# A change to a kernel

A Trainium2 kernel in raw Bass. Each change is traced through the code before it is run; then its result is given, and at the end why.

## The inputs

From the reference program:

~~~python
kernel_name = 'mk_seq_preln_d1_jaxref_r2_5c68e9'
_drawn_inputs = setup_inputs
def setup_inputs(seed: int=0):
    np.random.seed(seed)
    _w = jnp.asarray
    def _L0_attn_setup():
        import jax, jax.numpy as jnp
        import numpy as np
        import math
        B, N, E, D = (4, 4096, 512, 64)
        key = jax.random.key(seed)
        kx, kq, kk, kv, ko = jax.random.split(key, 5)
        x = jax.random.normal(kx, (B, N, E), dtype=jnp.float32)
        wq = jnp.sign(jax.random.normal(kq, (D, E), dtype=jnp.float32)) / math.sqrt(E)
        wk = jnp.sign(jax.random.normal(kk, (D, E), dtype=jnp.float32)) / math.sqrt(E)
        wv = jnp.sign(jax.random.normal(kv, (D, E), dtype=jnp.float32)) / math.sqrt(E)
        wo = jnp.sign(jax.random.normal(ko, (E, D), dtype=jnp.float32)) / math.sqrt(D)
        return {'x': x, 'wq': wq, 'wk': wk, 'wv': wv, 'wo': wo}
    _L0_attn_in = _L0_attn_setup()
    def _L0_ffn_setup():
        import jax, jax.numpy as jnp
        import numpy as np
        EPS = 1e-06
        SINKHORN_ITERS = 8
        def _sinkhorn(logits, num_iters=SINKHORN_ITERS, eps=EPS):
            t = jnp.log(jnp.clip(logits, eps, None))
            for _ in range(num_iters):
                t = t - jax.nn.logsumexp(t, axis=-2, keepdims=True)
                t = t - jax.nn.logsumexp(t, axis=-1, keepdims=True)
            return jnp.exp(t)
        key = jax.random.key(seed)
        k1, k2, k3 = jax.random.split(key, 3)
        b, n, d, e, h = (4, 2048, 512, 8, 1)
        x = jax.random.normal(k1, (b, n, d), dtype=jnp.float32)
        gate_w = jax.random.normal(k2, (h, d, e), dtype=jnp.float32) * d ** (-0.5)
        experts = jax.random.normal(k3, (e, d, d), dtype=jnp.float32) * d ** (-0.5)
        return {'x': x, 'gate_w': gate_w, 'experts': experts}
    _L0_ffn_in = _L0_ffn_setup()
    _d = {'L0_attn_x': _L0_attn_in['x'], 'L0_attn_wq': _L0_attn_in['wq'], 'L0_attn_wk': _L0_attn_in['wk'], 'L0_attn_wv': _L0_attn_in['wv'], 'L0_attn_wo': _L0_attn_in['wo'], 'L0_ffn_gate_w': _L0_ffn_in['gate_w'], 'L0_ffn_experts': _L0_ffn_in['experts']}
    _x0 = _d['L0_attn_x']
    _d['L0_attn_x'] = jax.random.normal(jax.random.fold_in(jax.random.key(seed), 1), (8, 4096, 512), dtype=_x0.dtype)
    del _x0
    return _d
def setup_inputs(seed=0):
    import zlib
    import numpy as np
    out = dict(_drawn_inputs(seed))
    spreads = {}
    factors = {'L0_ffn_gate_w': 32.529, 'L0_ffn_experts': 31.91}
    for name, (base, spread) in spreads.items():
        noise = np.random.default_rng([zlib.crc32(name.encode()), seed]).standard_normal(out[name].shape)
        drawn = base * np.exp(spread * noise) if base else spread * noise
        out[name] = jnp.asarray(drawn.astype(out[name].dtype))
    for name, factor in factors.items():
        out[name] = (out[name] * factor).astype(out[name].dtype)
    return out
~~~

## The kernel

This version passes the check below. Parts that the changes do not touch are left out, as marked.

~~~python
from contextlib import ExitStack
def linear_attention_moe_kernel(nc, x, wq, wk, wv, wo, gate_w, experts, out):
    import concourse.bass as bass
    from concourse import mybir
    F32, F16, I32 = mybir.dt.float32, mybir.dt.float16, mybir.dt.int32
    ALU, ACT, AX = mybir.AluOpType, mybir.ActivationFunctionType, mybir.AxisListType
    P = 128
    B, N, E = x.shape
    D = wq.shape[0]
    X = experts.shape[0]
    CH = E // P
    TB = N // P
    K = B * TB
    GT = 4
    NPAIR = K // 2
    PB = TB // 2
    LAG = PB + 2
    RING = PB + 8
    CAP = N // X
    LN_EPS, CLIP_EPS, ITERS = 1e-5, 1e-6, 8
    OUT_SCALE = (3.0 / D) ** 0.5
    SY, SW, SQ, SGATE, SLOG, SX = 64.0, 256.0, 64.0, 16.0, 1.0 / 16, 16.0
    NC = 3 * D + X
    NA2 = X + 1
    QKV0 = NA2 + X
    LW = 2 * (NA2 + X)
    RB = 6
    AHEAD = 8
    TILES = -(-(K + X) // (RB * AHEAD)) * RB * AHEAD
    TABLE = TILES + AHEAD
    WIN = CAP // P + 1
    WX = WIN * X
    HT = TB // 2
    ROUNDS, SB = ITERS, 4
    BITS, BB = 30, 6
    SLOPE = 4.0
    NA = HT * P // 2
    EMPTY = float(1 << 20)
    ctx = ExitStack()
    with ctx:
        def sb(name, shape, dt):
            return ctx.enter_context(nc.sbuf_tensor(name, shape, dt))
        def pb(name, shape, dt):
            return ctx.enter_context(nc.psum_tensor(name, shape, dt))
        def sem(name):
            return ctx.enter_context(nc.semaphore(name))
        big = sb("big", [P, RING * 2 * E], F32)
        xr = big[:, :].rearrange("p (l t e) -> p l t e", l=RING, t=2)
        HE = X * CH * E // 2
# ... lines 50 to 58 left out
        y_w = sb("y_pair", [P, GT * E], F32)
        y_hi = y_w[:, 0:GT * E // 2].bitcast(F16).rearrange("p (i e) -> p i e", i=GT)
        y_lo = y_w[:, GT * E // 2:].bitcast(F16).rearrange("p (i e) -> p i e", i=GT)
        qkv = sb("qkv", [P, 2, 2, 3, 2, D], F16)
        w_hi = sb("w_hi", [P, CH, NC + X], F16)
        w_lo = sb("w_lo", [P, CH, NC + X], F16)
        woT = sb("woT", [P, E + NA2], F32)
        en = sb("en", [P, 2, D], F32)
        en_half = sb("en_half", [P, D], F32)
        g_hi = sb("g_hi", [P, 2, E + NA2], F16)
        g_lo = sb("g_lo", [P, 2, E + NA2], F16)
        ident = sb("ident", [P, P], F32)
        ident16 = sb("ident16", [P, P], F16)
        zero16 = sb("zero16", [P, P], F16)
        nid16 = sb("nid16", [P, P], F16)
        stats = sb("stats", [P, 2, GT, 6], F32)
        mv = sb("mv", [P, 2, GT, 2], F32)
        mvx = sb("mvx", [P, K, 2], F32)
        ssq1 = sb("ssq1", [P, K], F32)
        squares = sb("squares", [P, GT, E], F16)
        vpe = sb("vpe", [P, GT], F32)
        rstd = sb("rstd", [P, GT], F32)
        rs = sb("rs", [P, 2, 2], F32)
        nm = sb("nm", [P, 2, 2], F32)
        vpx = sb("vpx", [P, 2, 2], F32)
        nmr = sb("nmr", [P, 2, GT], F32)
        mhalf = sb("mhalf", [P, GT], F32)
        eps_s = sb("eps_s", [P, 1], F32)
        eps_1 = sb("eps_1", [P, 1], F32)
        LG = max((NPAIR + LAG) * LW + 2 * X, (2 * P + 6 * WX) * HT // 2)
        lg = sb("lg", [P, LG], F32)
        lgp = lg[:, 0:(NPAIR + LAG) * LW].rearrange("p (s c) -> p s c", c=LW)
        bank = [pb(f"bank{i}", [P, 512], F32) for i in range(2)]
        q_banks = pb("q_banks", [P, 3 * 512], F32)
        bank += [q_banks[:, i * 512:(i + 1) * 512] for i in range(3)]
        bank += [pb(f"bank{i}", [P, 512], F32) for i in range(5, 8)]
        p_xT, p_qkv, p_out, p_en, p_qT = bank[0:2], bank[2:4], bank[4:6], bank[6], bank[7]
        p_qT16 = p_qT[:, 0:P].bitcast(F16)
        sd = big[:, 8 * E:]
        wall = sd[0:D, 0:3 * E].rearrange("p (m e) -> p m e", m=3)
        wod = sd[:, 3 * E:4 * E].rearrange("p (c r d) -> p c r d", c=CH, r=2)
        gw = sd[:, 4 * E:4 * E + CH * X].rearrange("p (c j) -> p c j", c=CH)
        gwc = sd[:, 5 * E:5 * E + CH * X].rearrange("p (c j) -> p c j", c=CH)
        inv_e = sb("inv_e", [P, P], F32)
        BX, KX = B * X, K * X
        gates = sb("gates", [P, KX], F32)
        work_a = sb("work_a", [P, KX], F32)
        work_b, work_c = qT_w[:, 0:KX], qT_w[:, KX:2 * KX]
        g_halves = gates[:, :].rearrange("p (b h t j) -> p h t b j", b=B, h=2, t=HT)
        g_order = work_a[:, :].rearrange("p (t h b j) -> p t h b j", t=HT, h=2, b=B)
        gT = y_w[0:2 * BX, 0:HT * P]
        sd0 = sb("sd0", [P, K], F32)
        r1 = sb("r1", [P, K], F32)
        y0_w = y0[:, :, :].rearrange("p i e -> p (i e)")
        row, row_r = y0_w[:, 0:K], y0_w[:, K:2 * K]
        pos_i, lo_i, hi_i = (y0_w[:, (2 + i) * K:(3 + i) * K].bitcast(I32) for i in range(3))
        m_max, lo16, hi16 = (y0_w[:, 5 * K + i * K // 2:5 * K + (i + 1) * K // 2].bitcast(F16) for i in range(3))
        var1 = y0_w[:, 7 * K:8 * K]
# ... lines 117 to 148 left out
        before = sb("before", [P, P], F32)
# ... lines 150 to 193 left out
        s_y = sem("y_done")
        s_T = sem("y_transposed")
        s_hi = sem("y_high_part_done")
        s_lo = sem("y_rest_done")
        s_qkv = sem("qkv_done")
        s_ql = sem("qkv_rest_done")
# ... lines 200 to 257 left out
            def __init__(self, eng, sem):
                self.eng, self.sem, self.n = eng, sem, 0
            def __call__(self, ins, rounds=0):
                self.n += 1
                ins.then_inc(self.sem, 1)
                self.eng.wait_ge(self.sem, rounds + self.n)
                self.eng.nop(nofuse=True)
        def by_tile(a):
            return a.rearrange("p (b t j) -> p b t j", b=B, j=X)
        def to_tiles(a):
            return a.rearrange("p (b j) -> p b j", b=B).unsqueeze(2).to_broadcast([P, B, TB, X])
# ... lines 269 to 276 left out
            def load(q):
                sp.dma_start(xr[:, q % RING], x_v[q // PB, q % PB]).then_inc(s_ld[q % 4], 16)
            def stored(m):
                sp.wait_ge(s_st[m % 2], (m // 2 + 1) * 16)
# ... lines 281 to 304 left out
        def _(pool):
            count = [0]
            def link(ins, others=0):
                count[0] += 1 + others
                ins.then_inc(s_pool, 1)
                pool.wait_ge(s_pool, count[0])
            nc.gpsimd.memset(mhalf[:, :], -0.5)
            nc.gpsimd.memset(zero16[:, :], 0.0)
            nc.gpsimd.memset(inv_e[:, :], 1.0 / E)
            nc.gpsimd.memset(ident16[:, :], 0.0)
            nc.gpsimd.memset(nid16[:, :], 0.0)
            link(nc.gpsimd.memset(ident[:, :], 0.0))
            for m, v in ((ident, 1.0), (ident16, 1.0), (nid16, -1.0 / SX)):
                pool.affine_select(out=m[:, :], in_=m[:, :], compare_op=ALU.not_equal, fill=v, base=0,
                                   pattern=[[-1, P]], channel_multiplier=1).then_inc(s_const, 1)
            def normalise(q):
                h = q % 2
                v, m, r = vpx[:, h], nm[:, h], rs[:, h]
                pool.wait_ge(s_mv, 2 * q + 2)
                nc.gpsimd.tensor_scalar(v, mvx[:, 2 * q:2 * q + 2, 1], LN_EPS, SY ** -2, ALU.add, ALU.mult).then_inc(s_pool, 1)
                link(nc.gpsimd.tensor_scalar(m, mvx[:, 2 * q:2 * q + 2, 0], -1.0, None, ALU.mult), 1)
                link(nc.gpsimd.tensor_tensor(r, v, mhalf[:, 0:2], ALU.pow))
                for i in range(2):
                    k = 2 * q + i
                    if k >= 4:
                        pool.wait_ge(s_T, k - 3)
                    nc.gpsimd.tensor_scalar(y0[:, k % 4], xr[:, q % RING, i], m[:, i:i + 1], r[:, i:i + 1],
                                            ALU.add, ALU.mult).then_inc(s_y, 1)
                nc.gpsimd.tensor_tensor(sd0[:, 2 * q:2 * q + 2], v, r, ALU.mult).then_inc(s_sd, 1)
            nc.gpsimd.memset(one1[:, :], 1.0)
            nc.gpsimd.memset(eps_s[:, :], LN_EPS * SY ** -2)
            nc.gpsimd.memset(eps_1[:, :], LN_EPS)
            nc.gpsimd.memset(ones1[:, :], 1.0)
            I = dict(allow_small_or_imprecise_dtypes=True)
            nc.gpsimd.iota(win_x[:, :], [[P * WIN, X]], base=0, channel_multiplier=0, **I)
            nc.gpsimd.iota(iota_t[:, :], [[1, TABLE]], base=0, channel_multiplier=0, **I)
            nc.gpsimd.iota(iota_c[:, :, :], [[1, WX], [0, HT]], base=0, channel_multiplier=0, **I)
            nc.gpsimd.iota(tok_a[:, :], [[P, B]], base=0, channel_multiplier=1, **I)
            nc.gpsimd.iota(tok_b[:, :], [[1, TB]], base=1, channel_multiplier=0, **I)
            nc.gpsimd.iota(win_f[:, :], [[-WIN, X]], base=0, channel_multiplier=1, **I)
            for r in range(BITS):
                nc.gpsimd.memset(bits_f[:, r:r + 1], float(1 << (BITS - 1 - r)))
                nc.gpsimd.memset(bits_2f[:, r:r + 1], float((1 << (BITS - 1 - r)) | (1 << (BITS - 1 - r)) // 2))
            nc.gpsimd.memset(bits_f[:, BITS:BITS + 1], 0.0)
            nc.gpsimd.memset(mask_a[:, :], 1.0)
            nc.gpsimd.memset(mask_b[:, :], 1.0)
            nc.gpsimd.memset(pair[:, :], 0.0)
            nc.gpsimd.memset(quarter[:, :], 1.0 / SLOPE)
            nc.gpsimd.memset(before[:, :], 1.0).then_inc(s_const2, 1)
            pool.wait_ge(s_const2, 1)
            pool.affine_select(out=before[:, :], in_=before[:, :], compare_op=ALU.is_gt, fill=0.0, base=0,
# ... lines 356 to 393 left out
            def scatter(i):
                pool.indirect_dma_start(rows, bass.IndirectOffsetOnAxis(ap=idx_s[:, i:i + 1], axis=0), yo[:, i], None,
                                        bounds_check=B * N - 1, oob_is_err=False).then_inc(s_sc[i], 16)
# ... lines 397 to 402 left out
            def gather(j):
                pool.indirect_dma_start(xg[:, j], None, rows,
                                        bass.IndirectOffsetOnAxis(ap=idx_g[:, j:j + 1], axis=0),
                                        bounds_check=B * N - 1, oob_is_err=False).then_inc(s_ga[j], 16)
# ... lines 407 to 424 left out
                                pool.nop()
                            pool.nop()
                with pool.Else():
                    pool.nop()
                pool.nop()
            for i in range(4):
                pool.wait_ge(s_sc[i], nq * 16 + 16)
                pool.nop(nofuse=True)
            for j in range(AHEAD):
                pool.wait_ge(s_ga[j], (nq + (1 - j // 4)) // 2 * 16 + 16)
                pool.nop(nofuse=True)
        @block.scalar
        def _(act):
            for h in range(2):
                act.wait_ge(s_setup_pe, h + 1)
                for c in range(2):
                    ins = nc.scalar.activation(w_hi[:, 2 * h + c, X:NC], bank[h][:, c * 3 * D:(c + 1) * 3 * D],
                                               ACT.Copy, scale=SW)
                ins.then_inc(s_setup_a, 1)
            nc.scalar.activation(w_hi[:, :, NC:NC + X], gw, ACT.Copy, scale=SGATE)
            nc.scalar.activation(w_hi[:, :, 0:X], gw, ACT.Copy, scale=SGATE).then_inc(s_setup_a, 1)
            act.wait_ge(s_setup_pe, 3)
            nc.scalar.activation(woT[:, 0:E], bank[2][:, :], ACT.Copy).then_inc(s_setup_a, 1)
            act.wait_ge(s_setup_pe, 5)
            nc.scalar.activation(woT[:, E:E + NA2], bank[4][:, 0:NA2], ACT.Copy).then_inc(s_setup_a, 1)
            def high(q, i):
                k = 2 * q + i
                act.wait_ge(s_T, k + 1)
                nc.scalar.activation(y_hi[:, k % 4], p_xT[i][:, :], ACT.Copy).then_inc(s_hi, 1)
            def square(m, i):
                k = 2 * m + i
                act.wait_ge(s_x1, k + 1)
                if k >= 4:
                    act.wait_ge(s_sq, k - 3)
                nc.scalar.activation(squares[:, k % 4], xr[:, m % RING, i], ACT.Square, bias=mvx[:, k, 0:1], scale=-1.0,
                                     accum_out=ssq1[:, k:k + 1]).then_inc(s_sq, 1)
            def qkv_high(s):
                act.wait_ge(s_qkv, s + 1)
                nc.scalar.activation(qkv[:, s % 2, :, :, 0, :].rearrange("p t m d -> p (t m) d"),
                                     p_qkv[s % 2][:, QKV0:QKV0 + 6 * D].rearrange("p (m d) -> p m d", m=6),
                                     ACT.Copy, scale=SQ / (SY * SW))
            def logits(s, a1, a2):
                act.wait_ge(s_qkv, s + 1)
                first, w = (0, NA2 + X) if a1 and a2 else (NA2, X) if a1 else (0, NA2)
                step = (QKV0 + 6 * D if a1 else NA2 + 2 * NC) - first
                src = q_banks[:, (s % 2) * 512 + first:(s % 2) * 512 + first + 2 * step]
                place = s * LW + first
                gap = w if a1 else NA2 + 2 * X
                dst = lg[:, place:place + 2 * gap]
                nc.scalar.activation(dst.rearrange("p (i c) -> p i c", i=2)[:, :, 0:w],
                                     src.rearrange("p (i c) -> p i c", i=2)[:, :, 0:w], ACT.Copy).then_inc(s_lg, 1)
            def g_high(b, s):
                act.wait_ge(s_g, b + 1)
                nc.scalar.activation(g_hi[:, b % 2, E:E + NA2], p_qkv[(s + 1) % 2][:, 0:NA2], ACT.Copy,
                                     scale=OUT_SCALE * SLOG / (SQ * SQ)).then_inc(s_gh, 1)
                nc.scalar.activation(g_hi[:, b % 2, 0:E], p_out[0][:, :], ACT.Copy, scale=OUT_SCALE / (SQ * SQ)).then_inc(s_gh, 1)
            def copy_qT(s):
                act.wait_ge(s_qt, s + 1)
                nc.scalar.activation(qT[:, s % RING].rearrange("p t n -> p (t n)"), p_qT16, ACT.Copy).then_inc(s_qc, 1)
            high(0, 0)
            high(0, 1)
            for s in range(NPAIR + LAG):
                m = s - LAG
                a1, a2 = s < NPAIR, m >= 0
                if s + 1 < NPAIR:
                    high(s + 1, 0)
                if a2:
                    square(m, 0)
                if a1:
                    qkv_high(s)
                logits(s, a1, a2)
                if s % PB == 1 and PB < s <= NPAIR + 1:
                    g_high(s // PB - 1, s)
                if s + 1 < NPAIR:
                    high(s + 1, 1)
                if 0 < s <= NPAIR:
                    copy_qT(s - 1)
                if a2:
                    square(m, 1)
            act.wait_ge(s_var1, 1)
            nc.scalar.activation(var1, var1, ACT.Sqrt, bias=eps_1[:, :]).then_inc(s_sd1, 1)
            def expert_high(j):
                act.wait_ge(s_ex[j % 4], 16 * (j // 4 + 1))
                nc.scalar.activation(e_hi[:, j], e_f[:, j % 4], ACT.Copy, scale=SX).then_inc(s_eh, 1)
            def expert_rest(j):
                for c in range(CH):
                    act.wait_ge(s_ep, j * CH + c + 1)
                    nc.scalar.activation(e_lo[:, j, c], bank[6 + c % 2][:, :], ACT.Copy, scale=SX).then_inc(s_el, 1)
            expert_high(0)
            expert_high(1)
            for j in range(X - 1):
                expert_rest(j)
                if j + 2 < X:
                    expert_high(j + 2)
            act.wait_ge(s_gates, 1)
            for q in range(4):
                for h in range(2):
                    t = slice(q * HT // 4, (q + 1) * HT // 4)
                    ins = nc.scalar.activation(g_order[:, t, h], g_halves[:, h, t], ACT.Copy)
                ins.then_inc(s_go, 1)
            for q in range(4):
                act.wait_ge(s_gt, q + 1)
                w = HT * P // 4
                nc.scalar.activation(gT[:, q * w:(q + 1) * w], bank[1 + q][0:2 * BX, 0:w], ACT.Copy).then_inc(s_gc, 1)
            act.wait_ge(s_gc, 4)
            junk_a = qT_w[0:2 * BX, KX:KX + NA // 2].bitcast(F16)
# ... lines 531 to 538 left out
            with act.Fori(0, B) as b:
                for h in range(2):
                    act.wait_ge(s_eq, b * 2 + h + 1)
                    act.wait_ge(s_list, b * 2 + h + 1)
                    act.nop(nofuse=True)
                    nc.scalar.activation(oh_w[:, h, 0], eq_w[:, h], ACT.Copy, scale=tok_a[:, bass.ds(b, 1)]).then_inc(s_ea, 1)
                act.wait_ge(s_list, b * 2 + 4)
                act.nop(nofuse=True)
                nc.scalar.activation(win_list[0:2 * WX, bass.ds(b, 1)], bank[1][0:2 * WX, 0:P], ACT.Copy).then_inc(s_wl, 1)
            act.wait_ge(s_table, 3)
            nq = act.value_load(nq_i[0:1, 0:1], min_val=1, max_val=TILES // 4)
            def row_high(i, n):
                act.wait_ge(s_fT, n + 1)
                nc.scalar.activation(y_hi[:, i], p_xT[i % 2][:, :], ACT.Copy).then_inc(s_fhi, 1)
            def row_sd(i, n):
                act.wait_ge(s_fmv, n + 1)
                act.nop(nofuse=True)
                nc.scalar.activation(vpe[:, i:i + 1], mv[:, 0, i, 1:2], ACT.Sqrt, bias=eps_s[:, :],
                                     scale=SY ** -2).then_inc(s_fsd, 1)
            def row_y(i, j, n):
                act.wait_ge(s_frs, n + 1)
                act.nop(nofuse=True)
                nc.scalar.activation(y0[:, i], xg[:, j], ACT.Identity, bias=nmr[:, 0, i:i + 1],
                                     scale=rstd[:, i:i + 1]).then_inc(s_fy, 1)
            nc.scalar.activation(idx_g[:, :], table[:, 0:AHEAD], ACT.Copy).then_inc(s_idx, 1)
            row_sd(0, 0)
            row_sd(1, 1)
# ... lines 566 to 572 left out
            with act.Fori(0, TILES // (AHEAD * RB)) as block_of_rounds:
                with act.If(block_of_rounds * (2 * RB) < nq):
                    with act.Fori(0, RB) as r_in_block:
                        r = block_of_rounds * RB + r_in_block
                        for h in range(2):
                            with act.If(r * 2 + h < nq):
                                for i in range(4):
# ... lines 580 to 586 left out
                                    act.nop(nofuse=True)
                                    nc.scalar.activation(idx_g[:, j:j + 1], table[:, bass.ds(n + AHEAD, 1)], ACT.Copy)
                                    nc.scalar.activation(idx_s[:, i:i + 1], table[:, bass.ds(n, 1)], ACT.Copy).then_inc(s_idx, 1)
                            with act.Else():
                                act.nop()
# ... lines 592 to 594 left out
                act.nop()
        @block.vector
        def _(dve):
            for h in range(2):
                dve.wait_ge(s_setup_a, h + 1)
                for c in range(2):
                    ins = nc.vector.scalar_tensor_tensor(
                        w_lo[:, 2 * h + c, X:NC], bank[h][:, c * 3 * D:(c + 1) * 3 * D], SW,
                        w_hi[:, 2 * h + c, X:NC], ALU.mult, ALU.subtract)
                ins.then_inc(s_setup_v, 1)
            dve.wait_ge(s_setup_a, 3)
            for f in (0, NC):
                nc.vector.scalar_tensor_tensor(w_lo[:, :, f:f + X], gw, SGATE, w_hi[:, :, f:f + X],
                                               ALU.mult, ALU.subtract)
            dve.wait_ge(s_setup_pe, 4)
            nc.vector.tensor_tensor(gwc, gw, bank[3][:, 0:X].unsqueeze(1).to_broadcast([P, CH, X]),
                                    ALU.subtract).then_inc(s_setup_v, 1)
            def x_stats(q, i):
                k = 2 * q + i
                if i == 0:
                    dve.wait_ge(s_ld[q % 4], (q // 4 + 1) * 16)
                nc.vector.bn_stats(stats[:, q % 2, i], xr[:, q % RING, i]).then_inc(s_bn, 1)
            def x_moments(q):
                for i in range(2):
                    dve.wait_ge(s_bn, 2 * q + i + 1)
                    nc.vector.bn_aggr(mvx[:, 2 * q + i], stats[:, q % 2, i]).then_inc(s_mv, 1)
            def rest(q, i):
                k = 2 * q + i
                dve.wait_ge(s_hi, k + 1)
                nc.vector.tensor_tensor(y_lo[:, k % 4], p_xT[i][:, :], y_hi[:, k % 4], ALU.subtract).then_inc(s_lo, 1)
            def qkv_rest(s):
                dve.wait_ge(s_lg, s + 1)
                nc.vector.scalar_tensor_tensor(qkv[:, s % 2, :, :, 1, :].rearrange("p t m d -> p (t m) d"),
                                               p_qkv[s % 2][:, QKV0:QKV0 + 6 * D].rearrange("p (m d) -> p m d", m=6),
                                               SQ / (SY * SW), qkv[:, s % 2, :, :, 0, :].rearrange("p t m d -> p (t m) d"),
                                               ALU.mult, ALU.subtract).then_inc(s_ql, 1)
            def add(m, i):
                dve.wait_ge(s_o, 2 * m + i + 1)
                nc.vector.scalar_tensor_tensor(xr[:, m % RING, i], p_out[i][:, :], 1.0 / SQ, xr[:, m % RING, i],
                                               ALU.mult, ALU.add).then_inc(s_x1, 1)
            def energy(b):
                dve.wait_ge(s_en, b + 1)
                nc.vector.tensor_copy(en_half[:, :], p_en[:, 0:D]).then_inc(s_half, 1)
                dve.wait_ge(s_half, b + 1)
                nc.vector.tensor_tensor(en[:, :, :], p_en[:, D:2 * D].unsqueeze(1).to_broadcast([P, 2, D]),
                                        en_half[:, :].unsqueeze(1).to_broadcast([P, 2, D]), ALU.add).then_inc(s_ec, 1)
            def g_rest(b, s):
                dve.wait_ge(s_gh, 2 * b + 1)
                nc.vector.scalar_tensor_tensor(g_lo[:, b % 2, E:E + NA2], p_qkv[(s + 1) % 2][:, 0:NA2],
                                               OUT_SCALE * SLOG / (SQ * SQ), g_hi[:, b % 2, E:E + NA2],
                                               ALU.mult, ALU.subtract).then_inc(s_g9, 1)
                dve.wait_ge(s_gh, 2 * b + 2)
                nc.vector.scalar_tensor_tensor(g_lo[:, b % 2, 0:E], p_out[0][:, :], OUT_SCALE / (SQ * SQ),
                                               g_hi[:, b % 2, 0:E], ALU.mult, ALU.subtract).then_inc(s_gl, 1)
            for q in range(3):
                for i in range(2):
                    x_stats(q, i)
                x_moments(q)
            rest(0, 0)
            rest(0, 1)
            for s in range(NPAIR + LAG):
                m = s - LAG
                g_step = s % PB == 1 and PB < s <= NPAIR + 1
                if g_step:
                    energy(s // PB - 1)
                if m >= 0:
                    add(m, 0)
                if s + 1 < NPAIR:
                    rest(s + 1, 0)
                if s + 3 < NPAIR:
                    x_stats(s + 3, 0)
                if m >= 0:
                    add(m, 1)
                if s < NPAIR:
                    qkv_rest(s)
                if g_step:
                    g_rest(s // PB - 1, s)
                if s + 1 < NPAIR:
                    rest(s + 1, 1)
                if s + 3 < NPAIR:
                    x_stats(s + 3, 1)
                    x_moments(s + 3)
            chain = Chain(dve, s_dve)
            V = nc.vector
            A, Bw, Cw = work_a[:, :], work_b, work_c
            G = gates[:, :]
            def tiles(a):
                return a.rearrange("p (k j) -> p k j", j=X)
            def rows_(a):
                return a.unsqueeze(2).to_broadcast([P, K, X])
            def by_expert(a):
                return a.rearrange("p (b j t) -> p b j t", b=B, j=X)
            def sums(a):
                return V.tensor_reduce(part[:, :].rearrange("p (b j) -> p b j", b=B), by_expert(a), AX.X, ALU.add)
            G2 = Bw
            total = bank[0][:, 0:BX]
            def by_pair(a):
                return a.rearrange("p (s i) -> p s i", i=2)
            mean_o = lgp[:, LAG:LAG + NPAIR, X:LW:LW // 2 + X]
            dve.wait_ge(s_sq, K)
            dve.wait_ge(s_lg, NPAIR + LAG)
            chain(V.scalar_tensor_tensor(by_pair(var1), mean_o, (SQ * SLOG) ** -2, mean_o, ALU.mult, ALU.mult))
            V.scalar_tensor_tensor(var1, ssq1[:, :], 1.0 / E, var1, ALU.mult, ALU.subtract).then_inc(s_var1, 1)
            dve.wait_ge(s_sd, NPAIR)
            chain(V.tensor_tensor(A.rearrange("p (s i j) -> p s i j", i=2, j=X),
                                  lgp[:, 0:NPAIR, NA2:NA2 + 2 * X].rearrange("p s (i j) -> p s i j", i=2),
                                  by_pair(sd0[:, :]).unsqueeze(3).to_broadcast([P, NPAIR, 2, X]), ALU.mult))
# ... lines 702 to 770 left out
            def by_row(a):
                return a.rearrange("p (b t j) -> p b j t", b=B, j=X)
            def rows3(a):
                return a.rearrange("p (b j t) -> p b j t", b=B, j=X)
            def rows2(a):
                return a.rearrange("p (r t) -> p r t", t=TB)
            def of_row(a):
                return a.unsqueeze(2).to_broadcast([P, BX, TB])
            def of_row3(a):
                return a.rearrange("p (b j) -> p b j", b=B).unsqueeze(3).to_broadcast([P, B, X, TB])
            def f16(a):
                b = a.bitcast(F16)
                return b[:, 0:KX], b[:, KX:2 * KX]
            def starts(scan):
                ends = rows2(scan)[:, :, TB - 1]
                V.tensor_copy(prev[:, 1:BX], ends[:, 0:BX - 1])
                chain(V.memset(prev[:, 0:1], 0.0))
                chain(V.tensor_tensor(part[:, :], ends, prev[:, :], ALU.subtract))
                V.engine_nop().then_inc(s_part, 1)
            (above, equal), (prefix, low), (flag, chosen) = f16(Bw), f16(Cw), f16(A)
# ... lines 791 to 799 left out
            dve.wait_ge(s_sum, ROUNDS + 1)
            chain(V.tensor_tensor(lim[:, :], lim[:, :], total, ALU.subtract))
            chain(V.tensor_tensor(rows2(low), rows2(prefix), of_row(lim[:, :]), ALU.is_lt))
            chain(V.tensor_tensor(low, low, equal, ALU.mult))
# ... lines 804 to 816 left out
            def xb(a):
                return a[:, :].rearrange("p (j b) -> p j b", j=X)
            V.tensor_reduce(tot[:, :], counts, AX.X, ALU.add)
            chain(V.tensor_copy(xb(sel), counts))
            chain(V.tensor_tensor_scan(excl[:, :], one1[:, :].to_broadcast([P, BX]), sel[:, :], 0.0, ALU.mult, ALU.add))
            chain(V.tensor_tensor(excl[:, :], excl[:, :], sel[:, :], ALU.subtract))
            chain(V.tensor_scalar(nt_i[:, :], tot[:, :], P - 1.0, None, ALU.add))
            chain(V.tensor_single_scalar(nt_i[:, :], nt_i[:, :], 7, ALU.arith_shift_right))
            chain(V.tensor_copy(nt_f[:, :], nt_i[:, :]))
            chain(V.tensor_tensor_scan(cum[:, :], one1[:, :].to_broadcast([P, X]), nt_f[:, :], 0.0, ALU.mult, ALU.add))
            chain(V.tensor_tensor(start[:, :], cum[:, :], nt_f[:, :], ALU.subtract))
            chain(V.tensor_scalar(nq_i[:, :], cum[:, X - 1:X], 1.0, 3.0, ALU.max, ALU.add))
            V.tensor_single_scalar(nq_i[:, :], nq_i[:, :], 2, ALU.arith_shift_right).then_inc(s_table, 1)
            chain(V.scalar_tensor_tensor(corr[:, :], start[:, :], float(P), xb(excl)[:, :, 0], ALU.mult, ALU.subtract))
            chain(V.tensor_tensor(xb(base_i), xb(excl), corr[:, :].unsqueeze(2).to_broadcast([P, X, B]), ALU.add))
            V.tensor_single_scalar(tile_i[:, :], base_i[:, :], 7, ALU.arith_shift_right)
            chain(V.tensor_single_scalar(off_i[:, :], base_i[:, :], P - 1, ALU.bitwise_and))
            V.tensor_copy(tile_f[:, :], tile_i[:, :])
            chain(V.tensor_tensor(xb(off_f), xb(off_i), win_x[:, :].unsqueeze(2).to_broadcast([P, X, B]), ALU.add))
            chain(V.tensor_tensor(lim[:, :], bank[0][:, 0:BX], prev[:, :], ALU.subtract))
            chain(V.tensor_tensor(lim[:, :].rearrange("p (b j) -> p j b", b=B), lim[:, :].rearrange("p (b j) -> p j b", b=B),
                                  xb(off_f), ALU.add))
# ... lines 839 to 870 left out
            def row_stats(n, j, r):
                i = j % 4
                dve.wait_ge(s_ga[j], r * 16 + 16)
                dve.nop(nofuse=True)
                V.bn_stats(stats[:, 0, i], xg[:, j]).then_inc(s_fbn, 1)
                dve.wait_ge(s_fbn, n + 1)
                dve.nop(nofuse=True)
                V.bn_aggr(mv[:, 0, i], stats[:, 0, i]).then_inc(s_fmv, 1)
            def row_rstd(n, i):
                dve.wait_ge(s_fsd, n + 1)
                V.reciprocal(rstd[:, i:i + 1], vpe[:, i:i + 1]).then_inc(s_frc, 1)
                dve.wait_ge(s_frc, n + 1)
                V.scalar_tensor_tensor(nmr[:, 0, i:i + 1], mv[:, 0, i, 0:1], -1.0, rstd[:, i:i + 1],
                                       ALU.mult, ALU.mult).then_inc(s_frs, 1)
            def row_rest(i, n):
                dve.wait_ge(s_fhi, n + 1)
                V.tensor_tensor(y_lo[:, i], p_xT[i % 2][:, :], y_hi[:, i], ALU.subtract).then_inc(s_flo, 1)
            row_stats(0, 0, 0)
            row_stats(1, 1, 0)
# ... lines 890 to 919 left out
        def _(pe):
# ... lines 921 to 925 left out
                    for m in range(3):
                        ins = nc.tensor.transpose(bank[h][:, c * 3 * D + m * D:c * 3 * D + (m + 1) * D],
                                                  wall[:, m, (2 * h + c) * P:(2 * h + c + 1) * P], ident[0:D, 0:D])
                ins.then_inc(s_setup_pe, 1)
            for c in range(CH):
                ins = nc.tensor.transpose(bank[2][:, c * P:(c + 1) * P], wod[:, c].rearrange("p r d -> p (r d)"),
                                          ident[:, :])
            ins.then_inc(s_setup_pe, 1)
            for c in range(CH):
                ins = nc.tensor.matmul(bank[3][:, 0:X], inv_e[:, :], gw[:, c], start=c == 0, stop=c == CH - 1)
            ins.then_inc(s_setup_pe, 1)
            pe.wait_ge(s_setup_v, 3)
            for c in range(CH):
                nc.tensor.matmul(bank[4][:, 0:X], wod[:, c].rearrange("p r d -> p (r d)"), gwc[:, c],
                                 start=c == 0, stop=c == CH - 1)
            for c in range(CH):
                ins = nc.tensor.matmul(bank[4][:, X:NA2], wod[:, c].rearrange("p r d -> p (r d)"), inv_e[:, 0:1],
                                       start=c == 0, stop=c == CH - 1)
            ins.then_inc(s_setup_pe, 1)
            pe.wait_ge(s_setup_a, 5)
            def transpose(q, i):
                k = 2 * q + i
                pe.wait_ge(s_y, k + 1)
                for c in range(CH):
                    ins = nc.tensor.transpose(p_xT[i][:, c * P:(c + 1) * P], y0[:, k % 4, c * P:(c + 1) * P], ident[:, :])
                ins.then_inc(s_T, 1)
            def project(s, i):
                k = 2 * s + i
                if i == 0 and s >= 2:
                    pe.wait_ge(s_lg, s - 1)
                    pe.wait_ge(s_ql, s - 1)
                pe.wait_ge(s_lo, k + 1)
                o = p_qkv[s % 2][:, NA2 + i * NC:NA2 + (i + 1) * NC]
                w = slice(i * X, i * X + NC)
                for c in range(CH):
                    f = slice(c * P, (c + 1) * P)
                    nc.tensor.matmul(o, y_hi[:, k % 4, f], w_hi[:, c, w], start=c == 0, stop=False)
                    nc.tensor.matmul(o, y_hi[:, k % 4, f], w_lo[:, c, w], start=False, stop=False)
                    ins = nc.tensor.matmul(o, y_lo[:, k % 4, f], w_hi[:, c, w], start=False, stop=c == CH - 1)
                return ins
            def logits2(s, m, i):
                b = m // PB
                if m % PB == 0 and i == 0:
                    pe.wait_ge(s_gl, b + 1)
                if s >= NPAIR and i == 0:
                    pe.wait_ge(s_lg, s - 1)
                    pe.wait_ge(s_ql, min(s - 1, NPAIR))
                o = p_qkv[s % 2][:, i * (NA2 + 2 * NC):i * (NA2 + 2 * NC) + NA2]
                for g, start in ((g_hi, True), (g_lo, False)):
                    ins = nc.tensor.matmul(o, qT[:, m % RING, i], g[:, b % 2, E:E + NA2], start=start, stop=not start)
                return ins
            def attend(m, i):
                b = m // PB
                if m > 0:
                    pe.wait_ge(s_x1, 2 * m + i - 1)
                for g, start in ((g_hi, True), (g_lo, False)):
                    ins = nc.tensor.matmul(p_out[i][:, :], qT[:, m % RING, i], g[:, b % 2, 0:E], start=start, stop=not start)
                ins.then_inc(s_o, 1)
            def g_product(b, s):
                m = s - LAG
                pe.wait_ge(s_ec, b + 1)
                pe.wait_ge(s_lg, s)
                pe.wait_ge(s_ql, min(s, NPAIR))
                if m >= 0:
                    pe.wait_ge(s_x1, 2 * m + 1)
                en_w = en[:, :, :].rearrange("p r d -> p (r d)")
                nc.tensor.matmul(p_qkv[(s + 1) % 2][:, 0:NA2], en_w, woT[:, E:E + NA2], start=True, stop=True)
                nc.tensor.matmul(p_out[0][:, :], en_w, woT[:, 0:E], start=True, stop=True).then_inc(s_g, 1)
            def energy_and_qT(q):
                first, last = q % PB == 0, q % PB == PB - 1
                pe.wait_ge(s_ql, q + 1)
                if q > 0:
                    pe.wait_ge(s_qc, q)
                for i in range(2):
                    ins = nc.tensor.transpose(p_qT16[:, i * P:(i + 1) * P], qkv[:, q % 2, i, 0].rearrange("p a d -> p (a d)"),
                                              ident16[:, :])
                ins.then_inc(s_qt, 1)
                if first and q > 0:
                    pe.wait_ge(s_ec, q // PB)
                for i in range(2):
                    ins = nc.tensor.matmul(p_en[:, 0:P], qkv[:, q % 2, i, 2].rearrange("p a d -> p (a d)"),
                                           qkv[:, q % 2, i, 1].rearrange("p a d -> p (a d)"), start=first and i == 0,
                                           stop=last and i == 1)
                if last:
                    ins.then_inc(s_en, 1)
            transpose(0, 0)
            transpose(0, 1)
            for s in range(NPAIR + LAG):
                m = s - LAG
                a1, a2 = s < NPAIR, m >= 0
                g_step = s % PB == 1 and PB < s <= NPAIR + 1
                if s % PB == 2 and PB < s <= NPAIR + 2:
                    pe.wait_ge(s_g9, s // PB)
                for i in range(2):
                    if a1:
                        ins = project(s, i)
                    if a2:
                        ins = logits2(s, m, i)
                    if i == 1:
                        ins.then_inc(s_qkv, 1)
                        if g_step:
                            g_product(s // PB - 1, s)
                    if a2:
                        attend(m, i)
                    if s + 1 < NPAIR:
                        transpose(s + 1, i)
                if 0 < s <= NPAIR:
                    energy_and_qT(s - 1)
            def expert_rest(j):
                pe.wait_ge(s_eh, j + 1)
                pe.wait_ge(s_ex[j % 4], 16 * (j // 4 + 1))
                for c in range(CH):
                    if j * CH + c >= 2:
                        pe.wait_ge(s_el, j * CH + c - 1)
                    p_ex = bank[6 + c % 2][:, :]
                    nc.tensor.matmul(p_ex, ident[:, :], e_f[:, j % 4, c], start=True, stop=False)
                    nc.tensor.matmul(p_ex, nid16[:, :], e_hi[:, j, c], start=False, stop=True).then_inc(s_ep, 1)
            for r in range(ROUNDS):
                pe.wait_ge(s_part, r + 1)
                nc.tensor.matmul(bank[0][:, 0:BX], ones1[:, :], part[:, :], start=True, stop=True).then_inc(s_sum, 1)
                if r > 0:
                    expert_rest(r - 1)
            for t in range(HT):
                q, c = t // (HT // 4), t % (HT // 4)
                if c == 0:
                    pe.wait_ge(s_go, q + 1)
                ins = nc.tensor.transpose(bank[1 + q][0:2 * BX, c * P:(c + 1) * P],
                                          g_order[:, t].rearrange("p h b j -> p (h b j)"), ident[:, :])
                if c == HT // 4 - 1:
                    ins.then_inc(s_gt, 1)
            T2 = 2 * BX
            pe.wait_ge(s_const2, 4)
            def half_above(step):
                pe.wait_ge(s_cand, step)
                pe.nop(nofuse=True)
                nc.tensor.matmul(bank[5][0:T2, 0:1], pair[0:T2, 0:T2], quarter[0:T2], start=True, stop=False)
# ... lines 1062 to 1104 left out
            def row_transpose(i, n):
                pe.wait_ge(s_fy, n + 1)
                for c in range(CH):
                    ins = nc.tensor.transpose(p_xT[i % 2][:, c * P:(c + 1) * P], y0[:, i, c * P:(c + 1) * P], ident[:, :])
                ins.then_inc(s_fT, 1)
            row_transpose(0, 0)
            row_transpose(1, 1)
            with pe.Fori(0, TILES // (AHEAD * RB)) as block_of_rounds:
                with pe.If(block_of_rounds * (2 * RB) < nq):
                    with pe.Fori(0, RB) as r_in_block:
                        r = block_of_rounds * RB + r_in_block
                        for h in range(2):
                            with pe.If(r * 2 + h < nq):
                                for i in range(4):
# ... lines 1119 to 1124 left out
                                    for c in range(CH):
                                        f = slice(c * P, (c + 1) * P)
                                        nc.tensor.matmul(p_out[i % 2][:, :], y_hi[:, i, f], e_hi[:, j, c], start=c == 0, stop=False)
                                        nc.tensor.matmul(p_out[i % 2][:, :], y_hi[:, i, f], e_lo[:, j, c], start=False, stop=False)
                                        ins = nc.tensor.matmul(p_out[i % 2][:, :], y_lo[:, i, f], e_hi[:, j, c], start=False,
                                                               stop=c == CH - 1)
                                    ins.then_inc(s_fmm, 1)
# ... lines 1132 to 1137 left out
_INS = ["L0_attn_x", "L0_attn_wq", "L0_attn_wk", "L0_attn_wv", "L0_attn_wo", "L0_ffn_gate_w", "L0_ffn_experts"]
def kernel(**inputs):
# ... lines 1140 to 1145 left out
    for name in _INS:
        a = _np.ascontiguousarray(inputs[name])
        arrays[f"in_{name}_dram"] = a
        args.append(nc.dram_tensor(f"in_{name}_dram", a.shape, _mybir.dt.from_np(a.dtype), kind="ExternalInput").ap())
    shape = inputs["L0_attn_x"].shape
    args.append(nc.dram_tensor("out_0_dram", shape, _mybir.dt.float32, kind="ExternalOutput").ap())
# ... lines 1152 to 1155 left out
~~~

## The check

Each version is built for the chip and then run in the instruction-level simulator with its race detector on. The run must end, and the outputs must be finite and agree with the reference within bounds. A version can fail by a data race, a semaphore race, a deadlock, NaN or inf, wrong values, a read of memory that it has not written, or a refusal by the build. The simulator fills memory that was never written with NaN and refuses most reads of bytes that still belong to an earlier tile. The race detector takes semaphore waits and drains, with what follows from them, as order. Queue order serves between TensorE's matmuls and transposes, except in the row-tile case below; on another engine it does not order a compute instruction's write after an earlier compute instruction's read, whatever the distance. It also counts as data races, when nothing orders them, two engines on one PSUM bank and 32-partition quadrant, reads included; two matmuls from different row tiles of one tiling mode into one bank and quadrant; and two Pool instructions in which different Q7 cores both read or both write the same 16 partitions, the cores being counted from each operand's start partition. A wait on an engine's compute instruction covers its earlier compute instructions. Most reads of SBUF or PSUM bytes last written under another tensor's name are refused, padding included.

## Change 1, to the kernel above

~~~diff
--- before.py
+++ after.py
@@ -88,7 +88,8 @@
         LG = max((NPAIR + LAG) * LW + 2 * X, (2 * P + 6 * WX) * HT // 2)
         lg = sb("lg", [P, LG], F32)
         lgp = lg[:, 0:(NPAIR + LAG) * LW].rearrange("p (s c) -> p s c", c=LW)
-        bank = [pb(f"bank{i}", [P, 512], F32) for i in range(2)]
+        x_banks = pb("x_banks", [P, 2 * 512], F32)
+        bank = [x_banks[:, i * 512:(i + 1) * 512] for i in range(2)]
         q_banks = pb("q_banks", [P, 3 * 512], F32)
         bank += [q_banks[:, i * 512:(i + 1) * 512] for i in range(3)]
         bank += [pb(f"bank{i}", [P, 512], F32) for i in range(5, 8)]
@@ -327,7 +328,7 @@
                 for i in range(2):
                     k = 2 * q + i
                     if k >= 4:
-                        pool.wait_ge(s_T, k - 3)
+                        pool.wait_ge(s_T, q - 1)
                     nc.gpsimd.tensor_scalar(y0[:, k % 4], xr[:, q % RING, i], m[:, i:i + 1], r[:, i:i + 1],
                                             ALU.add, ALU.mult).then_inc(s_y, 1)
                 nc.gpsimd.tensor_tensor(sd0[:, 2 * q:2 * q + 2], v, r, ALU.mult).then_inc(s_sd, 1)
@@ -447,10 +448,10 @@
             nc.scalar.activation(woT[:, 0:E], bank[2][:, :], ACT.Copy).then_inc(s_setup_a, 1)
             act.wait_ge(s_setup_pe, 5)
             nc.scalar.activation(woT[:, E:E + NA2], bank[4][:, 0:NA2], ACT.Copy).then_inc(s_setup_a, 1)
-            def high(q, i):
-                k = 2 * q + i
-                act.wait_ge(s_T, k + 1)
-                nc.scalar.activation(y_hi[:, k % 4], p_xT[i][:, :], ACT.Copy).then_inc(s_hi, 1)
+            def high(q):
+                act.wait_ge(s_T, q + 1)
+                nc.scalar.activation(y_hi[:, 2 * q % 4:2 * q % 4 + 2].rearrange("p i e -> p (i e)"), x_banks[:, :],
+                                     ACT.Copy).then_inc(s_hi, 1)
             def square(m, i):
                 k = 2 * m + i
                 act.wait_ge(s_x1, k + 1)
@@ -481,26 +482,25 @@
             def copy_qT(s):
                 act.wait_ge(s_qt, s + 1)
                 nc.scalar.activation(qT[:, s % RING].rearrange("p t n -> p (t n)"), p_qT16, ACT.Copy).then_inc(s_qc, 1)
-            high(0, 0)
-            high(0, 1)
+            high(0)
             for s in range(NPAIR + LAG):
                 m = s - LAG
                 a1, a2 = s < NPAIR, m >= 0
+                if 0 < s <= NPAIR:
+                    copy_qT(s - 1)
+                if m > 0:
+                    square(m - 1, 0)
                 if s + 1 < NPAIR:
-                    high(s + 1, 0)
-                if a2:
-                    square(m, 0)
+                    high(s + 1)
+                if m > 0:
+                    square(m - 1, 1)
                 if a1:
                     qkv_high(s)
                 logits(s, a1, a2)
                 if s % PB == 1 and PB < s <= NPAIR + 1:
                     g_high(s // PB - 1, s)
-                if s + 1 < NPAIR:
-                    high(s + 1, 1)
-                if 0 < s <= NPAIR:
-                    copy_qT(s - 1)
-                if a2:
-                    square(m, 1)
+            for i in range(2):
+                square(NPAIR - 1, i)
             act.wait_ge(s_var1, 1)
             nc.scalar.activation(var1, var1, ACT.Sqrt, bias=eps_1[:, :]).then_inc(s_sd1, 1)
             def expert_high(j):
@@ -618,10 +618,11 @@
                 for i in range(2):
                     dve.wait_ge(s_bn, 2 * q + i + 1)
                     nc.vector.bn_aggr(mvx[:, 2 * q + i], stats[:, q % 2, i]).then_inc(s_mv, 1)
-            def rest(q, i):
-                k = 2 * q + i
-                dve.wait_ge(s_hi, k + 1)
-                nc.vector.tensor_tensor(y_lo[:, k % 4], p_xT[i][:, :], y_hi[:, k % 4], ALU.subtract).then_inc(s_lo, 1)
+            def rest(q):
+                i = slice(2 * q % 4, 2 * q % 4 + 2)
+                dve.wait_ge(s_hi, q + 1)
+                nc.vector.tensor_tensor(y_lo[:, i].rearrange("p i e -> p (i e)"), x_banks[:, :],
+                                        y_hi[:, i].rearrange("p i e -> p (i e)"), ALU.subtract).then_inc(s_lo, 1)
             def qkv_rest(s):
                 dve.wait_ge(s_lg, s + 1)
                 nc.vector.scalar_tensor_tensor(qkv[:, s % 2, :, :, 1, :].rearrange("p t m d -> p (t m) d"),
@@ -650,30 +651,27 @@
                 for i in range(2):
                     x_stats(q, i)
                 x_moments(q)
-            rest(0, 0)
-            rest(0, 1)
+            rest(0)
             for s in range(NPAIR + LAG):
                 m = s - LAG
                 g_step = s % PB == 1 and PB < s <= NPAIR + 1
                 if g_step:
                     energy(s // PB - 1)
+                if m > 0:
+                    add(m - 1, 1)
+                if s + 3 < NPAIR:
+                    x_stats(s + 3, 0)
+                    x_stats(s + 3, 1)
+                    x_moments(s + 3)
+                if s + 1 < NPAIR:
+                    rest(s + 1)
                 if m >= 0:
                     add(m, 0)
-                if s + 1 < NPAIR:
-                    rest(s + 1, 0)
-                if s + 3 < NPAIR:
-                    x_stats(s + 3, 0)
-                if m >= 0:
-                    add(m, 1)
                 if s < NPAIR:
                     qkv_rest(s)
                 if g_step:
                     g_rest(s // PB - 1, s)
-                if s + 1 < NPAIR:
-                    rest(s + 1, 1)
-                if s + 3 < NPAIR:
-                    x_stats(s + 3, 1)
-                    x_moments(s + 3)
+            add(NPAIR - 1, 1)
             chain = Chain(dve, s_dve)
             V = nc.vector
             A, Bw, Cw = work_a[:, :], work_b, work_c
@@ -948,13 +946,14 @@
                 pe.wait_ge(s_y, k + 1)
                 for c in range(CH):
                     ins = nc.tensor.transpose(p_xT[i][:, c * P:(c + 1) * P], y0[:, k % 4, c * P:(c + 1) * P], ident[:, :])
-                ins.then_inc(s_T, 1)
+                if i == 1:
+                    ins.then_inc(s_T, 1)
             def project(s, i):
                 k = 2 * s + i
                 if i == 0 and s >= 2:
                     pe.wait_ge(s_lg, s - 1)
                     pe.wait_ge(s_ql, s - 1)
-                pe.wait_ge(s_lo, k + 1)
+                pe.wait_ge(s_lo, s + 1)
                 o = p_qkv[s % 2][:, NA2 + i * NC:NA2 + (i + 1) * NC]
                 w = slice(i * X, i * X + NC)
                 for c in range(CH):
@@ -1016,6 +1015,10 @@
                 g_step = s % PB == 1 and PB < s <= NPAIR + 1
                 if s % PB == 2 and PB < s <= NPAIR + 2:
                     pe.wait_ge(s_g9, s // PB)
+                if s + 1 < NPAIR:
+                    pe.wait_ge(s_lo, s + 1)
+                    for i in range(2):
+                        transpose(s + 1, i)
                 for i in range(2):
                     if a1:
                         ins = project(s, i)
@@ -1027,8 +1030,6 @@
                             g_product(s // PB - 1, s)
                     if a2:
                         attend(m, i)
-                    if s + 1 < NPAIR:
-                        transpose(s + 1, i)
                 if 0 < s <= NPAIR:
                     energy_and_qT(s - 1)
             def expert_rest(j):
~~~

### Trace

1. Hunks in order.
 - `x_banks` [P, 1024] F32 replaces two one-bank tensors; `bank[0:2]`, hence `p_xT`, become slices of it.
 - Pool `normalise`: the wait on `s_T` goes from k-3 to q-1.
 - `high(q)`: one ACTIVATE over both banks into two `y_hi` slots; `s_hi` now counts pairs.
 - ACT loop: `copy_qT(s-1)` moves to the head, squares lag one step, `high(s+1)` follows `square(m-1, 0)`; a tail of two squares is added.
 - DVE `rest(q)`: one op over both banks; `s_lo` counts pairs.
 - DVE loop: `add(m-1,1)`, `x_stats`, `x_moments`, `rest(s+1)`, then `add(m,0)`; a tail add follows.
 - PE `transpose` increments `s_T` only at i == 1.
 - `project` waits `s_lo` for s+1.
 - PE loop: transposes of pair s+1 move ahead of `project(s)` behind `pe.wait_ge(s_lo, s + 1)`; the old place goes.

2. Constants: N=4096, P=128, so TB=32, PB=16, LAG=18; B=8, K=256, NPAIR=128. The loop runs s = 0..145. The g steps are s = 17, 33, ..., 129.

3. Are the operands legal? `x_banks` is 4 KiB per partition, two banks, the same total as before. A transpose still targets one bank, 4 × 128 columns. The Trainium skill (Advanced Engine Details) says one instruction may read several PSUM banks, so ACT and DVE may read 1024 columns. The DVE op has one PSUM and one SBUF tensor input. `2 * q % 4` is 0 or 2, so the slice holds two adjacent slots and `(i e)` merges contiguously. Closed.

4. `y0` reuse: slot k%4 was last read by the transposes of pair q-2, and `s_T` ≥ q-1 means pairs 0..q-2 are transposed. For q=2 the wait is 1, met by pair 0. Closed.

5. `x_banks` reuse: the transposes of s+1 wait `s_lo` ≥ s+1, which is `rest(s)`; that waits `s_hi` ≥ s+1, which is `high(s)`. Both readers are past, so neither an overwrite nor a bank conflict arises. ACT and DVE are ordered by `s_hi`. At s=0 the wait is for 1, met by `rest(0)` before the loop.

6. `y_hi`/`y_lo` reuse: `high(q)` overwrites slots that `project(q-2)` reads. It waits on `transpose(q,1)`, issued in PE step q-1, after `project(q-2)` in step q-2. The TensorE page has matmuls completing in program order, so the wait covers it. `rest(q)` inherits that through `s_hi`. Closed.

7. `stats` reuse: does `x_stats(s+3)`, now ahead of `rest(s+1)`, race with the `bn_aggr` reads of pair s+1? Between them `x_moments(s+2)` makes DVE wait on `s_bn` from `bn_stats` of pair s+2, issued after those reads; that wait covers them. Closed.

8. `qkv` reuse: `qkv_high(s)` waits `s_qkv` ≥ s+1, a PE instruction of step s, behind `energy_and_qT(s-2)` of step s-1. Closed.

9. Now the order of waits, since three queues were rearranged. At ACT step s, `copy_qT(s-1)` waits `s_qt` ≥ s. The increment comes from `energy_and_qT(s-1)`, the last thing in PE step s. So ACT cannot pass its step head until PE has passed everything before that call. Does any PE wait of step s need ACT work behind that head, or DVE work behind such ACT work?

10. First trips. Step 0: no copy; ACT does `high(1)` after PE's transposes of pair 1, which need `rest(0)`; fine. Step 1: PE transposes pair 2 after `rest(1)`, projects pair 1, then `energy_and_qT(0)` waits `s_ql` ≥ 1, given by DVE step 0. ACT `copy_qT(0)` then passes, `high(2)` follows, and DVE `rest(2)` follows that. It runs.

11. Step 17 (first g step): m = -1. `g_product(0, 17)` waits `s_ec` ≥ 1, from `energy(0)` at the head of DVE step 17, plus `s_lg` ≥ 17 and `s_ql` ≥ 17, from step 16. `if m >= 0` skips the `s_x1` wait. It runs.

12. Steps from 18, m ≥ 0: `attend(m,0)` waits `s_x1` ≥ 2m-1, given by `add(m-1,0)` in DVE step s-1. `attend(m,1)` waits 2m, given by `add(m-1,1)`, which stands before `rest(s+1)` in DVE step s. Neither needs ACT step s. `logits2` at s=18 waits `s_gl` ≥ 1 from step 17. It runs.

13. Step 33, m = 15. PE runs the transposes of 34, `project(33,0)`, `logits2`, `attend(15,0)`, `project(33,1)`, `logits2`, increments `s_qkv`, then `g_product(1, 33)`. That has `pe.wait_ge(s_x1, 2 * m + 1)`, that is 31. The adds count (0,0) as 1, (14,1) as 30, and (15,0) as 31. So PE needs `add(15, 0)`.

14. DVE step 33: `energy(1)`, `add(14,1)`, the stats and moments of 36, then `rest(34)`, and only then `add(15,0)`. `rest(34)` waits `s_hi` ≥ 35. `high` increments once per pair, and the 35th increment is `high(34)`.

15. ACT step 33: `copy_qT(32)`, `square(14,0)`, `high(34)`. `copy_qT(32)` waits `s_qt` ≥ 33. `energy_and_qT(q)` brings it to q+1, so 33 needs `energy_and_qT(32)`, called at the end of PE step 33, behind `g_product(1, 33)`.

16. Is there a way out of this ring? PE `g_product` waits for DVE `add(15,0)`; DVE stands at `rest(34)` for ACT `high(34)`; ACT stands at `copy_qT(32)` for PE behind `g_product`. Each queue issues in order, and the printed code raises `s_x1`, `s_hi` and `s_qt` only in `add`, `high` and `energy_and_qT`. The old order escaped: `add(m,0)` came before any `rest(s+1, ...)`, and `copy_qT` came after both `high` calls' usual place for the first half. The ring stands on every schedule.

17. Some Sync lines (loads, stores) are left out; they only feed `s_ld` and consume `s_x1`/`s_sq`, and cannot raise `s_x1`, `s_hi` or `s_qt` in place of the compute engines.

18. Weighing: no unordered access was found in steps 4 to 8. The cycle at step 33 is certain and independent of timing, so the run is expected to stop there with PE, ACT and DVE waiting on each other.

Verdict before the run: it deadlocks (chance of passing: 3 in 100).

### Result

The version deadlocked.

~~~text
DeadlockException: Deadlock detected!
simulate(): machine quiescent with 33 timeline(s) still parked — deadlock:
  core 0 I-1330: parked on SemWait { wait: SyncWait { sync_type: semaphore, id: 112, ant_name: Some("x_moments_done"), wait_mode: sem_ge_imm, wait_value: Some(76), wait_reg: None }, receive_overhead_ns: 35 }
  core 0 I-191: parked on SemWait { wait: SyncWait { sync_type: semaphore, id: 131, ant_name: Some("x1_done"), wait_mode: sem_ge_imm, wait_value: Some(32), wait_reg: None }, receive_overhead_ns: 0 }
  core 0 I-2974: parked on SemWait { wait: SyncWait { sync_type: semaphore, id: 121, ant_name: Some("qT_done"), wait_mode: sem_ge_imm, wait_value: Some(33), wait_reg: None }, receive_overhead_ns: 8 }
  core 0 I-5440: parked on SemWait { wait: SyncWait { sync_type: semaphore, id: 116, ant_name: Some("y_high_part_done"), wait_mode: sem_ge_imm, wait_value: Some(35), wait_reg: None }, receive_overhead_ns: 7 }
[cut]
~~~

## Trying a fix

Steps 13 to 16 found it. `y_high_part_done` at 35 is DVE in `rest(34)`; `qT_done` at 33 is ACT in `copy_qT(32)`. `x1_done` at 32 is likely Sync's store of pair 15, not PE's wait for 31; `x_moments_done` at 76 is Pool's `normalise(37)`. PE's line is cut.

~~~diff
--- before.py
+++ after.py
@@ -664,8 +664,8 @@
                     x_stats(s + 3, 1)
                     x_moments(s + 3)
+                if m >= 0:
+                    add(m, 0)
                 if s + 1 < NPAIR:
                     rest(s + 1)
-                if m >= 0:
-                    add(m, 0)
                 if s < NPAIR:
                     qkv_rest(s)
~~~

`add(m, 0)` needs only `attend(m, 0)`, which PE issues before `g_product` and which needs nothing from ACT step s. So `s_x1` reaches 31, PE reaches `energy_and_qT(32)`, and `copy_qT(32)`, `high(34)` and `rest(34)` follow; steps 49 to 113 repeat this. The `s_x1` order is unchanged, and the paired transposes and reads stay. The risk is a hidden race or a left-out Sync wait on the later squares; loads past the first ring turn already worked, so it weighs little. Chance of passing: 87 in 100.

The patched version passed the check.

The pass confirms that no ring is left and that the checker finds no race; it was not run on a chip. The patch cures the fault and keeps the paired transposes and reads. It now holds `rest(s + 1)` behind `add(m, 0)` in DVE's queue. In change 1 `rest(s + 1)` could not run ahead of `attend(m, 0)` either: from s = 1 on it waits for `high(s + 1)`, which stands behind `copy_qT(s - 1)`, and that waits for `energy_and_qT(s - 1)` at the end of PE's step s. By the code, placing `copy_qT(s - 1)` behind `high(s + 1)` on ACT would open the ring too. The tries' reading of the `x1_done` wait rests on left-out Sync lines.

## Why change 1 failed

A queue that issues in order must not put a wait for another queue's later work in front of what that queue needs first; this follows from the printed order of the calls. Before the change, `add(m, 0)` preceded `rest(s + 1, 0)`, and `copy_qT` followed both `high` calls.

By the code, a chip would hang too (not run there); the Trainium skill's page on debugging hangs lists unsatisfiable semaphore waits as a cause.

The trace in hindsight. The forecast of a deadlock was right, and steps 13 to 16, which decided it, hold. Step 17, "they only feed `s_ld` and consume `s_x1`/`s_sq`", rested on left-out Sync lines, and its "only" is too narrow: the printed `stored` waits on `s_st` in multiples of 16, so a DMA must raise that semaphore too. That does not touch the ring. The patched version keeps the accesses of steps 4 to 8 and moves only `add(m, 0)` ahead of `rest(s + 1)` on DVE, so its pass supports those closures under the checker.

To carry over. When waits on several in-order queues are reordered, follow each blocking wait at the head of a step back through the other queues, and include the first trip on which a conditional wait such as the one under `if m >= 0` becomes active.
